# A change to a kernel

A Trainium2 kernel in raw Bass. Each change is traced through the code before it is run; then its result is given, and at the end why.

## The inputs

From the reference program:

~~~python
kernel_name = 'mk_conv_preact_d1_conv_nchw256_r2_ec796a'
_drawn_inputs = setup_inputs
def setup_inputs(seed: int=0):
    np.random.seed(seed)
    _w = jnp.asarray
    def _rec_inputs():
        import jax
        import jax.numpy as jnp
        _gk = jax.random.key(seed)
        x = -0.0002928 + 1 * jax.random.normal(jax.random.fold_in(_gk, 1), (4, 128, 32, 32), jnp.float32)
        return x
    x = _rec_inputs()
    def _L0_conv_setup():
        import jax, jax.numpy as jnp
        import numpy as np
        THRESHOLD = 10.0
        K = 24
        EPS = 1e-09
        BN_EPS = 1e-05
        key = jax.random.key(seed)
        k0, k1, k2, k3 = jax.random.split(key, 4)
        B, C, H, W = (4, 128, 32, 32)
        x = jax.random.normal(k0, (B, C, H, W), jnp.float32)
        fc_w = jax.random.normal(k1, (C, C), jnp.float32) * (1.0 / np.sqrt(C))
        fc_b = jax.random.normal(k2, (C,), jnp.float32) * 0.01
        dist_w = jax.random.normal(k3, (32, C), jnp.float32) * (1.0 / np.sqrt(C))
        bn_gamma = jnp.ones((C,), jnp.float32)
        bn_beta = jnp.zeros((C,), jnp.float32)
        return {'x': x, 'fc_w': fc_w, 'fc_b': fc_b, 'dist_w': dist_w, 'bn_gamma': bn_gamma, 'bn_beta': bn_beta}
    _L0_conv_all = _L0_conv_setup()
    _L0_conv_in = {k: v for k, v in _L0_conv_all.items() if k in ('fc_w', 'fc_b', 'dist_w', 'bn_gamma', 'bn_beta')}
    del _L0_conv_all
    return {'x': x, 'L0_conv_fc_w': _L0_conv_in['fc_w'], 'L0_conv_fc_b': _L0_conv_in['fc_b'], 'L0_conv_dist_w': _L0_conv_in['dist_w'], 'L0_conv_bn_gamma': _L0_conv_in['bn_gamma'], 'L0_conv_bn_beta': _L0_conv_in['bn_beta']}
def setup_inputs(seed=0):
    import zlib
    import numpy as np
    out = dict(_drawn_inputs(seed))
    spreads = {'L0_conv_bn_gamma': (1.0, 0.2), 'L0_conv_bn_beta': (0.0, 0.1)}
    factors = {}
    for name, (base, spread) in spreads.items():
        noise = np.random.default_rng([zlib.crc32(name.encode()), seed]).standard_normal(out[name].shape)
        drawn = base * np.exp(spread * noise) if base else spread * noise
        out[name] = jnp.asarray(drawn.astype(out[name].dtype))
    for name, factor in factors.items():
        out[name] = (out[name] * factor).astype(out[name].dtype)
    return out
~~~

## The kernel

This version passes the check below. Parts that the changes do not touch are left out, as marked.

~~~python
from contextlib import ExitStack
import concourse.bass as bass
from concourse import mybir
from concourse.alu_op_type import AluOpType as ALU
import numpy as np
ACT = mybir.ActivationFunctionType
AX = mybir.AxisListType
F32 = mybir.dt.float32
BF16 = mybir.dt.bfloat16
I32 = mybir.dt.int32
P = 128
B, C, N, E = 4, 128, 1024, 32
TILES = N // P
ALL = B * TILES
HALF = N // 2
TH = TILES // 2
PIECES = 3
NEAREST = 24
CHUNK = 64
CHUNKS = N // CHUNK
GROUP = 4
GN_EPS, BN_EPS, DEG_EPS = 1e-5, 1e-5, 1e-9
assert GN_EPS == BN_EPS
KEYS = 8
HS = TILES
SIGNS = 3
# ... lines 27 to 41 stand in the diff
SELF_MOST = 49.0
# ... lines 43 to 55 stand in the diff
    return c
def halves():
    return [(h, slice(h * HALF, (h + 1) * HALF)) for h in range(2)]
def build(nc, x, fc_wT, fc_b, dist_wide, gamma, beta, const, norm_rows, inv_rows, out):
    ctx = ExitStack()
    with ctx:
        def sb(name, shape, dt=F32):
            return ctx.enter_context(nc.sbuf_tensor(name, shape, dt))
# ... lines 64 to 67 left out
        x_sb = sb("x_sb", [P, B, N])
        xn = sb("xn", [P, B, N])
        y = xn
        cst = sb("cst", [P, C_END])
# ... lines 72 to 74 left out
        bias = sb("bias", [P, 1])
        ident_b = sb("ident_b", [P, P], BF16)
        gn_stats = sb("gn_stats", [P, B, 2, 6])
        gn_mv = sb("gn_mv", [P, B, 2])
        gn_dm = sb("gn_dm", [P, B])
        gn_q = sb("gn_q", [P, B])
        gn_nm = sb("gn_nm", [P, B])
        gn_sd = sb("gn_sd", [P, B])
# ... lines 83 to 88 stand in the diff
        nsq = sb("nsq", [P, B, TILES])
        vast = sb("vast", [P, TILES])
        noise = sb("noise", [P, B, TILES])
        x32 = sb("x32", [P, N])
        xr32 = sb("xr32", [P, N])
        xp = sb("xp", [P, 2, TILES, PIECES * C + 1], BF16)
        key = sb("key", [P, KEYS, N])
        cand = sb("cand", [P, 2, CHUNKS, 8])
# ... lines 97 to 102 stand in the diff
        H = sb("H", [P, HS, N], BF16)
        HT = sb("HT", [P, 2, TILES, N], BF16)
        cs = sb("cs", [P, B, TILES])
        picked = sb("picked", [P, 1])
        rdv = sb("rdv", [P, B, TILES])
        rde = sb("rde", [P, TILES])
        t32 = sb("t32", [P, N])
        tr32 = sb("tr32", [P, N])
# ... lines 111 to 117 stand in the diff
        pg = ps("pg", [P, 2, HALF])
        pt = ps("pt", [P, T_BANKS, HALF])
        po = ps("po", [P, 2, HALF])
# ... lines 121 to 138 stand in the diff
            if k < ALL:
# ... lines 140 to 156 stand in the diff
            sp.dma_start(cst[:, :], const).then_inc(s["const_in"], 16)
            sp.wait_ge(s["x_in0"], 32)
            sp.dma_start(x_sb[:, 1, :], x[1]).then_inc(s["x_in1"], 16)
            sp.dma_start(x_sb[:, 2:B, :], x[2:B].rearrange("b c n -> c b n")).then_inc(s["x_in23"], 16)
            def norms_out(b):
                sp.wait_ge(s["r_made"], 2 * (b + 1))
                sp.dma_start(norm_rows[b:b + 1, :], right[E:E + 1, b % 2, :]).then_inc(s["norm_out"], 16)
            def norms_in(b):
                sp.wait_ge(s["norm_out"], 16 * (b + 1))
                sp.dma_start(nsq[:, b, :], norm_rows[b, :].rearrange("(t p) -> p t", p=P),
                             allow_slow_non_contiguous=True).then_inc(s["norm_in"], 16)
            def inverse_out(b):
                sp.wait_ge(s["rdv_ready"], b + 1)
                sp.dma_start(inv_rows[b, :].rearrange("(t p) -> p t", p=P), rdv[:, b, :],
                             allow_slow_non_contiguous=True).then_inc(s["rdv_out"], 16)
            def inverse_in(b):
                if b > 1:
                    sp.wait_ge(s["o_used"], 2 * (b - 1))
                sp.wait_ge(s["rdv_out"], 16 * (b + 1))
                sp.dma_start(dvb[:, b % 2, :], inv_rows[b:b + 1, :].to_broadcast([P, N])).then_inc(s["dvb_in"], 16)
            def transpose(b, t):
                k = b * TILES + t
                if t == 0 and b > 1:
                    sp.wait_ge(s["o_ready"], 2 * (b - 1))
                sp.wait_ge(s["h_ready"], k + 1)
# ... lines 182 to 187 left out
            for b in range(B):
                for t in range(TILES):
                    transpose(b, t)
                    if b > 0 and t == 0:
                        inverse_in(b - 1)
                    if t == EMB_STEP - 1 and b + 2 < B:
# ... lines 194 to 210 stand in the diff
            group = cst[:, C_GROUP:C_GROUP + P]
# ... lines 212 to 221 stand in the diff
            def embed(b):
                p = pair["emb", b, 0]
                if b == 0:
                    pe.wait_ge(s["d_in"], 16)
                else:
                    pe.wait_ge(s["xn_ready"], b)
                for h, cols in halves():
                    if b == 0:
                        pe.wait_ge(s["xn0_ready"], h + 1)
                    bank_free(p, h)
                    pe.matmul(pg[:, h, :], dW[:, :], xn[:, b, cols], start=True, stop=False,
# ... lines 233 to 240 stand in the diff
                if b == 0:
                    pe.wait_ge(s["w_in"], 16 * 4)
                for h, _ in halves():
                    bank_free(p, h)
                    for i in range(TH):
                        n = h * HALF + i * P
                        mm = pe.matmul(pg[:, h, i * C:(i + 1) * C], xn[:, b, n:n + P], wT[:, :], start=True, stop=True,
                                       skip_group_check=True)
                    mm.then_inc(s["filled"], 1)
            def fill_key(b, t):
                p = pair["key", b, t]
                for h, cols in halves():
# ... lines 253 to 255 left out
                    if t == TH and h == 0:
                        pe.wait_ge(s["l_made"], 2 * b + 2)
                    bank_free(p, h)
                    rows = slice(h * SECOND, h * SECOND + ROWS)
# ... lines 260 to 270 stand in the diff
                    pe.wait_ge(s["x_lo"], 2 * (b + 1))
                    if b == 0:
                        pe.wait_ge(s["ones_cols"], 1)
                    if b > 0:
                        pe.wait_ge(s["t_scaled"], 2 * b)
                pe.wait_ge(s["h_ready"], k + 1)
                for j in range(TILES):
                    lhs = H[:, k % HS, j * P:(j + 1) * P]
                    at = j % T_BLOCKS * (C + 1)
                    for q in range(PIECES):
                        wide = C + 1 if q == 0 else C
                        mm = pe.matmul(pt[:, j // T_BLOCKS, at:at + wide], lhs, x_cols(b, t, q, wide),
                                       start=(t == 0 and j % T_BLOCKS == 0 and q == 0),
                                       stop=(t == TILES - 1 and q == PIECES - 1), skip_group_check=True)
                mm.then_inc(s["h_used"], 1)
            gathered = [0] * B
# ... lines 287 to 323 stand in the diff
                    for kind, bb, tt in pairs_of_step(b, t):
                        if kind == "key":
                            fill_key(bb, tt)
                        if kind == "x":
# ... lines 328 to 333 stand in the diff
                        gather(*GATHER[b, t])
                    if t == EMB_STEP and b + 2 < B:
# ... lines 336 to 346 stand in the diff
            act.dma_start(dW[:, :], dist_wide).then_inc(s["d_in"], 16)
            act.dma_start(wT[:, :], fc_wT).then_inc(s["w_in"], 16)
            act.dma_start(bias[:, :], fc_b).then_inc(s["w_in"], 16)
            act.dma_start(gb[:, 0:1], gamma).then_inc(s["w_in"], 16)
            act.dma_start(gb[:, 1:2], beta).then_inc(s["w_in"], 16)
            act.wait_ge(s["setup"], 1)
# ... lines 353 to 359 stand in the diff
                    act.wait_ge(s["filled"], 2 * p + h + 1)
                    act.activation(esq[:, cols], pg[:, h, :], ACT.Square).then_inc(s["e_sq"], 1)
            def operands(b):
                for h, cols in halves():
                    act.wait_ge(s["n_filled"], 2 * b + h + 1)
                    if b > 1:
                        act.wait_ge(s["norm_out"], 16 * (b - 1))
                    act.activation(left[:, b % 2, cols], pg[:, h, :], ACT.Identity, scale=cst[:, C_LR:C_LR + 1],
                                   bias=cst[:, C_LR + 1:C_LR + 2]).then_inc(s["l_made"], 1)
                    if b > 0:
                        act.activation(right[:, b % 2, cols], pg[:, h, :], ACT.Identity, scale=cst[:, C_LR + 2:C_LR + 3],
                                       bias=cst[:, C_LR + 3:C_LR + 4]).then_inc(s["r_made"], 1)
                for h in range(2):
                    act.wait_ge(s["l_made"], 2 * b + h + 1)
                    act.wait_ge(s["r_made"], 2 * b + h + 1)
                    act.sem_inc(s["drained"], 1)
# ... lines 376 to 388 left out
            def x_middle(b):
                for h in range(2):
                    act.wait_ge(s["x_res"], 2 * b + h + 1)
                    act.activation(x_cols(b, slice(h * TH, (h + 1) * TH), 1),
                                   xr32[:, h * HALF:(h + 1) * HALF].rearrange("p (t c) -> p t c", c=C),
                                   ACT.Copy).then_inc(s["x_mid"], 1)
            def drain_key(b, t):
                p = pair["key", b, t]
                k = b * TILES + t
                for h, cols in halves():
                    act.wait_ge(s["filled"], 2 * p + h + 1)
                    if h == 0 and k >= KEYS:
                        act.wait_ge(s["key_used"], k - KEYS + 1)
                    act.activation(key[:, k % KEYS, cols], pg[:, h, :], ACT.Copy).then_inc(s["drained"], 1)
            def mark(k):
                b, t = divmod(k, TILES)
                act.wait_ge(s["limited"], k + 1)
                if k >= SIGNS:
                    act.wait_ge(s["clipped"], k - SIGNS + 1)
                act.activation(sign[:, k % SIGNS, :], key[:, k % KEYS, :], ACT.Sign, scale=-KEY_SCALE,
                               bias=thr[:, k % THRS:k % THRS + 1], accum_out=cs[:, b, t:t + 1]).then_inc(s["signed"], 1)
            def t_high(b):
                for h, cols in halves():
                    act.wait_ge(s["t_scaled"], 2 * b + h + 1)
                    if h == 0 and b > 1:
                        act.wait_ge(s["o_ready"], 2 * (b - 1))
                    act.activation(tp[:, b % 2, 0, cols], t32[:, cols], ACT.Copy).then_inc(s["t_hi"], 1)
            def t_middle(b):
# ... lines 417 to 438 stand in the diff
                        if kind == "key":
                            drain_key(bb, tt)
                        if kind == "x":
                            drain_x(bb)
                        if kind == "emb":
                            squares(bb)
# ... lines 445 to 469 stand in the diff
            def x_tiles(a, h):
                return a[:, h * HALF:(h + 1) * HALF].rearrange("p (t c) -> p t c", c=C)
            def x_piece(b, h, q):
                return x_cols(b, slice(h * TH, (h + 1) * TH), q)
# ... lines 474 to 478 left out
            def x_low(b):
                for h in range(2):
                    pool.wait_ge(s["x_mid"], 2 * b + h + 1)
                    pool.tensor_tensor(x_piece(b, h, 2), x_tiles(xr32, h), x_piece(b, h, 1), ALU.subtract)\
                        .then_inc(s["x_lo"], 1)
            def t_residual(b):
                for h, cols in halves():
                    pool.wait_ge(s["t_hi"], 2 * b + h + 1)
                    pool.tensor_tensor(tr32[:, cols], t32[:, cols], tp[:, b % 2, 0, cols], ALU.subtract)\
                        .then_inc(s["t_res"], 1)
            def t_low(b):
                for h, cols in halves():
                    pool.wait_ge(s["t_mid"], 2 * b + h + 1)
                    pool.tensor_tensor(tp[:, b % 2, 2, cols], tr32[:, cols], tp[:, b % 2, 1, cols], ALU.subtract)\
                        .then_inc(s["t_lo"], 1)
            def residual(b, h):
                pool.wait_ge(s["o_used"], 2 * b + h + 1)
# ... lines 496 to 502 stand in the diff
                pool.tensor_scalar(H[:, k % HS, :], sign[:, k % SIGNS, :], -1.0, -0.5, ALU.add, ALU.mult)\
                    .then_inc(s["clipped"], 1)
            pool.wait_ge(s["gscale"], 2)
# ... lines 506 to 538 stand in the diff
            def signal(ins):
                chain[0] += 1
                ins.then_inc(s["step"], 1)
                return chain[0]
            def link(ins):
                dve.wait_ge(s["step"], signal(ins))
            def group_stats(a, z):
                for b in range(a, z):
                    for h in range(2):
                        ins = dve.bn_stats(gn_stats[:, b, h, :], x_sb[:, b, h * HALF:(h + 1) * HALF])
                return signal(ins)
            def group_moments(a, z):
                for b in range(a, z):
                    ins = dve.bn_aggr(gn_mv[:, b, :], gn_stats[:, b, :, :])
# ... lines 553 to 560 stand in the diff
                dve.wait_ge(s["gsd"], k + 1)
                dve.reciprocal(gn_rs[:, a:z], gn_sd[:, a:z]).then_inc(s["gscale"], 1)
            def self_noise(b):
                dve.wait_ge(s["norm_in"], 16 * (b + 1))
                link(dve.tensor_scalar(vast[:, :], nsq[:, b, :], -SELF_MOST / SELF_NOISE, LOWEST, ALU.is_lt, ALU.mult))
                link(dve.scalar_tensor_tensor(noise[:, b, :], nsq[:, b, :], SELF_NOISE, vast[:, :], ALU.mult, ALU.add))
                link(dve.tensor_scalar(noise[:, b, :], noise[:, b, :], HIGHEST, None, ALU.min))
            def candidates(k, chunks):
                if 0 in chunks:
                    dve.wait_ge(s["drained"], 2 * pair["key", k // TILES, k % TILES] + 2)
                for c in chunks:
                    ins = dve.max(cand[:, k % 2, c, :], key[:, k % KEYS, c * CHUNK:(c + 1) * CHUNK])
                if CHUNKS - 1 in chunks:
                    signal(ins)
            def limit(k):
# ... lines 576 to 580 left out
                dve.wait_ge(s["step"], chain[0])
                for r in range(3):
                    found = signal(dve.max(top[:, r, :], src))
                    ahead(4 * r, 4 * r + 2)
                    dve.wait_ge(s["step"], found)
                    if r < 2:
                        dst = cwork[:, r, :]
                        replaced = signal(dve.match_replace(dst, top[:, r, :], src, 2 * FIRST_OUT))
# ... lines 589 to 594 stand in the diff
                    read_flag(k - LAG)
# ... lines 596 to 603 stand in the diff
                under = dve.value_load(least[0:1, k % THRS:k % THRS + 1].bitcast(I32))
                with dve.If(under < UNDER_BITS):
# ... lines 606 to 608 left out
                dve.sem_inc(s["h_ready"], 1)
                dve.sem_inc(s["key_used"], 1)
            def pick(k):
# ... lines 612 to 614 left out
                def then(ins):
                    steps[0] += 1
                    ins.then_inc(s["slow_step"], 1)
                    dve.wait_ge(s["slow_step"], steps[0])
# ... lines 619 to 629 left out
                dve.sem_clear(s["slow_step"])
            def scale_t(b):
# ... lines 632 to 635 left out
                for js, banks, n in ((slice(0, full * T_BLOCKS), slice(0, full), T_BLOCKS),
                                     (slice(full * T_BLOCKS, TILES), slice(full, T_BANKS), TILES - full * T_BLOCKS)):
                    cols = pt[:, banks, C:n * (C + 1):C + 1]
                    ins = dve.tensor_scalar(rde[:, js].rearrange("p (a n) -> p a n", n=n), cols, DEG_EPS, None, ALU.max)
                link(ins)
                link(dve.reciprocal(rde[:, :], rde[:, :]))
                for h, groups in enumerate(T_GROUPS):
                    for j, n in groups:
                        blocks = pt[:, j // T_BLOCKS, j % T_BLOCKS * (C + 1):(j % T_BLOCKS + n) * (C + 1)]
                        ins = dve.tensor_tensor(t32[:, j * C:(j + n) * C].rearrange("p (j c) -> p j c", c=C),
                                                blocks.rearrange("p (j c) -> p j c", c=C + 1)[:, :, 0:C],
                                                rde[:, j:j + n].unsqueeze(2).to_broadcast([P, n, C]), ALU.mult)
                    ins.then_inc(s["t_scaled"], 1)
            def split_last_t(b):
                for h, cols in halves():
                    dve.wait_ge(s["t_hi"], 2 * b + h + 1)
                    dve.tensor_tensor(tr32[:, cols], t32[:, cols], tp[:, b % 2, 0, cols], ALU.subtract)\
                        .then_inc(s["t_res"], 1)
                for h, cols in halves():
                    dve.wait_ge(s["t_mid"], 2 * b + h + 1)
                    dve.tensor_tensor(tp[:, b % 2, 2, cols], tr32[:, cols], tp[:, b % 2, 1, cols], ALU.subtract)\
                        .then_inc(s["t_lo"], 1)
            def invert_dv(b):
# ... lines 659 to 672 stand in the diff
            dve.memset(xp[:, :, :, C:C + 1], 1.0).then_inc(s["ones_cols"], 1)
            dve.wait_ge(s["x_in0"], 32)
            dve.wait_ge(s["step"], group_stats(0, 1))
            group_moments(0, 1)
            group_scale(0, 0, 1)
            group_inverse(0, 0, 1)
            dve.wait_ge(s["gscale"], 1)
            for h, cols in halves():
# ... lines 681 to 699 stand in the diff
                    if k == TILES - 2:
                        self_noise(1)
# ... lines 702 to 734 stand in the diff
            dve.wait_ge(s["stats_done"], 1)
            link(dve.tensor_tensor(centre[:, 0:1], bn_mv[:, 0:1], bias[:, :], ALU.add))
            dve.tensor_tensor(centre[:, 1:2], bias[:, :], centre[:, 0:1], ALU.subtract)
            dve.wait_ge(s["bn_sd"], 1)
            link(dve.reciprocal(bn_s[:, 1:2], bn_s[:, 0:1]))
# ... lines 740 to 751 stand in the diff
    dist_wide = np.zeros((C, P), np.float32)
    dist_wide[:, 0:E] = np.transpose(L0_conv_dist_w)
    dist_wide[:, SECOND:SECOND + E] = np.transpose(L0_conv_dist_w)
    arrays = {
        "x": np.ascontiguousarray(x).reshape(B, C, N),
# ... lines 757 to 772 left out
~~~

## The check

Each version is built for the chip and then run in the instruction-level simulator with its race detector on. The run must end, and the outputs must be finite and agree with the reference within bounds. A version can fail by a data race, a semaphore race, a deadlock, NaN or inf, wrong values, a read of memory that it has not written, or a refusal by the build. The simulator fills memory that was never written with NaN and refuses most reads of bytes that still belong to an earlier tile.

## Change 1, to the kernel above

~~~diff
--- before.py
+++ after.py
@@ -27,15 +27,15 @@
 THRS = 4
 LAG = 2
 AHEAD = 5
-X_STEP, EMB_STEP = 3, 5
+X_STEP, EMB_STEP, EMB_FIRST = 3, 6, 1
 T_BLOCKS = HALF // (C + 1)
 T_BANKS = -(-TILES // T_BLOCKS)
-POOL_SUMS = (1, 2)
 ROWS = E + 2
 SECOND = P // 2
 LAST_IN = -float(np.nextafter(np.float32(100), np.float32(200))) / 2
 FIRST_OUT = -float(np.nextafter(np.float32(-2 * LAST_IN), np.float32(200))) / 2
-UNDER = N - 2 * NEAREST - 0.5
+FULL = N - 2 * NEAREST
+UNDER = P * FULL - 0.5
 UNDER_BITS = int(np.float32(UNDER).view(np.int32))
 KEY_SCALE = float(np.nextafter(np.float32(1), np.float32(0)))
 SELF_NOISE = 2.0 ** -11
@@ -43,13 +43,16 @@
 LOWEST = -3.0e38
 HIGHEST = -1.0e-20
 C_GROUP, C_IDENT, C_SQ, C_LR = 0, P, 2 * P, 3 * P
-C_END = C_LR + 4
+C_ONE = C_LR + 4
+C_END = C_ONE + 1
 def constants():
     c = np.zeros((P, C_END), np.float32)
     c[:, C_GROUP:C_GROUP + P] = np.kron(np.eye(P // GROUP), np.full((GROUP, GROUP), 1.0 / GROUP))
     c[:, C_IDENT:C_IDENT + P] = np.eye(P)
+    c[:, C_ONE] = 1.0
     for row in (0, SECOND):
-        c[row:row + E, C_SQ + row + E:C_SQ + row + E + 2] = -0.5
+        for copy in (0, SECOND):
+            c[row:row + E, C_SQ + copy + E:C_SQ + copy + E + 2] = -0.5
         c[row:row + E, C_LR] = c[row:row + E, C_LR + 2] = 1.0
         c[row + E, C_LR + 1] = c[row + E + 1, C_LR] = 1.0
         c[row + E, C_LR + 2] = c[row + E + 1, C_LR + 3] = 1.0
@@ -83,6 +86,7 @@
         gn_rs = sb("gn_rs", [P, B])
         eps_col = sb("eps_col", [P, 1])
         warm = sb("warm", [P, 1])
+        filler = sb("filler", [P, HALF], BF16)
         esq = sb("esq", [P, N])
         left = sb("left", [P, 2, N])
         right = sb("right", [P, 2, N])
@@ -97,6 +101,7 @@
         cwork = sb("cwork", [P, 2, CHUNKS * 8])
         top = sb("top", [P, 3, 8])
         thr = sb("thr", [P, THRS])
+        low = sb("low", [P, THRS])
         least = sb("least", [P, THRS])
         work = sb("work", [P, N])
         sign = sb("sign", [P, SIGNS, N], BF16)
@@ -111,7 +116,7 @@
         tp = sb("tp", [P, 2, PIECES, N], BF16)
         dvb = sb("dvb", [P, 2, N])
         prod = sb("prod", [P, 2, HALF])
-        bn_st = sb("bn_st", [P, B * 2, 6])
+        bn_st = sb("bn_st", [P, B * 2 + 1, 6])
         bn_mv = sb("bn_mv", [P, 2])
         centre = sb("centre", [P, 2])
         bn_s = sb("bn_s", [P, 4])
@@ -121,18 +126,19 @@
         misc = ps("misc", [P, HALF])
         names = ("const_in d_in w_in x_in0 x_in1 x_in23 out_done setup ones_cols gstat gmean gdm gvar gsd gscale "
                  "xn0_ready xn_ready filled drained e_sq n_filled l_made r_made norm_out norm_in x_hi x_res x_mid "
-                 "x_lo limited signed flagged flag_read clipped key_used h_ready h_used t_scaled t_hi t_res "
-                 "t_mid t_lo rdv_ready rdv_out dvb_in o_ready o_used y_ready step slow_step stats_done bn_sd "
-                 "bn_affine silu_done sum_dve sum_pool").split()
+                 "x_lo limited signed lowered flagged flag_read clipped key_used h_ready h_used t_scaled t_hi t_res "
+                 "t_mid t_lo rdv_ready rdv_out dvb_in spread dvb_made o_ready o_used y_ready step slow_step stats_done bn_sd "
+                 "bn_affine silu_done summed filler_set").split()
         s = {n: sem("s_" + n) for n in names}
         ht_in = [sem(f"s_ht_in{t}") for t in range(TILES)]
         def x_cols(b, t, q, wide=C):
             at = q * C + (q > 0)
             return xp[:, b % 2, t, at:at + wide]
         T_GROUPS = [[(0, 3), (3, 1)], [(4, 2), (6, 2)]]
+        g_sums = [misc, misc, po[:, 0, :]]
         block = ctx.enter_context(nc.Block())
         first_pairs = [("emb", 0, 0), ("key", 0, 0), ("key", 0, 1), ("x", 0, 0), ("key", 0, 2), ("key", 0, 3),
-                       ("emb", 1, 0), ("key", 0, 4)]
+                       ("key", 0, 4)]
         def pairs_of_step(b, t):
             got = []
             k = b * TILES + t + AHEAD
@@ -140,17 +146,26 @@
                 got.append(("key", k // TILES, k % TILES))
             if t == X_STEP and b + 1 < B:
                 got.append(("x", b + 1, 0))
+            if b == 0 and t == EMB_FIRST:
+                got.append(("emb", 1, 0))
             if t == EMB_STEP and b + 2 < B:
                 got.append(("emb", b + 2, 0))
             return got
         pair = {f: p for p, f in enumerate(first_pairs + [f for b in range(B) for t in range(TILES)
                                                            for f in pairs_of_step(b, t)])}
-        GATHER = {(b, t): (g, n) for b in range(B) for t in range(TILES) for g, n in
-                  ([(b - 1, 12)] if b == B - 1 and t >= 4 else
-                   [(b - 1, 8)] if b > 0 and t >= 4 else
-                   [(b - 2, 8)] if b > 1 and t < 2 else [])}
-        def silus_before(b, h):
-            return [1, 2, 3, 3, 4, 4, 5, 6][2 * b + h]
+        GATHER = {}
+        for b in range(1, B):
+            for t in range(3, TILES):
+                GATHER[b, t] = (b - 1, 10 if b == B - 1 and t > 3 else 8)
+            if b + 1 < B:
+                GATHER[b + 1, 0] = (b - 1, 8)
+        def parts(b):
+            return [(0, HALF), (HALF, 3 * HALF // 2), (3 * HALF // 2, N)] if b == B - 1 else [(0, HALF), (HALF, N)]
+        SILUS = [(b, a, z) for b in range(B) for a, z in ([(0, HALF), (HALF, N)] if b == 0 else
+                                                          parts(b) if b == B - 1 else [(0, N)])]
+        SUMS = [(b, a, z) for b in range(B) for a, z in parts(b)]
+        def silus_before(b, z):
+            return 1 + [sb == b and sa < z <= sz for sb, sa, sz in SILUS].index(True)
         @block.sync
         def _(sp):
             sp.dma_start(x_sb[:, 0, 0:HALF], x[0, :, 0:HALF]).then_inc(s["x_in0"], 16)
@@ -194,17 +209,12 @@
                         norms_out(b + 2)
                     if t == EMB_STEP and b + 2 < B:
                         norms_in(b + 2)
-                    if t == TILES - 1:
+                    if t == TILES - 1 and b < B - 1:
                         inverse_out(b)
-            inverse_in(B - 1)
-            sums = {"sum_dve": 0, "sum_pool": 0}
-            for b in range(B):
-                for h, cols in halves():
-                    by = "sum_pool" if h == 1 and b in POOL_SUMS else "sum_dve"
-                    sums[by] += 1
-                    sp.wait_ge(s[by], sums[by])
-                    sp.dma_start(out[b, :, cols], y[:, b, cols]).then_inc(s["out_done"], 16)
-            sp.wait_ge(s["out_done"], 16 * 2 * B)
+            for i, (b, a, z) in enumerate(SUMS):
+                sp.wait_ge(s["summed"], i + 1)
+                sp.dma_start(out[b, :, a:z], y[:, b, a:z]).then_inc(s["out_done"], 16)
+            sp.wait_ge(s["out_done"], 16 * len(SUMS))
         @block.tensor
         def _(pe):
             ident = cst[:, C_IDENT:C_IDENT + P]
@@ -212,10 +222,10 @@
             sqsum = cst[:, C_SQ:C_SQ + P]
             def group_means(k, a, z):
                 pe.wait_ge(s["gstat"], k + 1)
-                pe.matmul(misc[:, 0:z - a], group, gn_mv[:, a:z, 0], start=True, stop=True).then_inc(s["gmean"], 1)
+                pe.matmul(g_sums[k][:, 0:z - a], group, gn_mv[:, a:z, 0], start=True, stop=True).then_inc(s["gmean"], 1)
             def group_variances(k, a, z):
                 pe.wait_ge(s["gdm"], k + 1)
-                pe.matmul(misc[:, B:B + z - a], group, gn_q[:, a:z], start=True, stop=True).then_inc(s["gvar"], 1)
+                pe.matmul(g_sums[k][:, B:B + z - a], group, gn_q[:, a:z], start=True, stop=True).then_inc(s["gvar"], 1)
             def bank_free(p, h):
                 if p > 0:
                     pe.wait_ge(s["drained"], 2 * (p - 1) + h + 1)
@@ -233,8 +243,9 @@
                               skip_group_check=True).then_inc(s["filled"], 1)
             def norms(b):
                 for h, cols in halves():
+                    rows = slice(h * SECOND, h * SECOND + E)
                     pe.wait_ge(s["e_sq"], 2 * b + h + 1)
-                    pe.matmul(pg[:, h, :], sqsum, esq[:, cols], start=False, stop=True,
+                    pe.matmul(pg[:, h, :], sqsum[rows, :], esq[rows, cols], start=False, stop=True,
                               skip_group_check=True).then_inc(s["n_filled"], 1)
             def fill_x(b):
                 p = pair["x", b, 0]
@@ -260,11 +271,11 @@
                     pe.matmul(pg[:, h, :], left[rows, b % 2, t * P:(t + 1) * P], right[rows, b % 2, cols],
                               start=True, stop=True).then_inc(s["filled"], 1)
             def flag(k):
-                pe.wait_ge(s["signed"], k + 1)
+                pe.wait_ge(s["lowered"], k + 1)
                 if k > 0:
                     pe.wait_ge(s["flag_read"], k)
-                pe.matmul(misc[0:1, 0:P], cs[:, k // TILES, k % TILES:k % TILES + 1], ident, start=True, stop=True)\
-                    .then_inc(s["flagged"], 1)
+                pe.matmul(misc[0:1, 0:1], low[:, k % THRS:k % THRS + 1], cst[:, C_ONE:C_ONE + 1], start=True,
+                          stop=True).then_inc(s["flagged"], 1)
             def scatter(k):
                 b, t = divmod(k, TILES)
                 if t == 0:
@@ -287,37 +298,58 @@
             def gather(b, n):
                 banks = pg if b == B - 1 else po
                 for i in range(gathered[b], gathered[b] + n):
-                    h, q, j = i // (PIECES * TILES), i // TILES % PIECES, i % TILES
+                    part, q, j = i // (PIECES * TILES), i // TILES % PIECES, i % TILES
+                    a, z = parts(b)[part]
                     if i == 0:
                         for t in range(TILES):
                             pe.wait_ge(ht_in[t], 16 * (b + 1))
                         if b == B - 1:
                             pe.wait_ge(s["drained"], 2 * len(pair))
                     if q == 0 and j == 0 and 0 < b < B - 1:
-                        pe.wait_ge(s["o_used"], 2 * (b - 1) + h + 1)
-                    if h == 0 and j % TH == 0:
+                        pe.wait_ge(s["o_used"], 2 * (b - 1) + part + 1)
+                    if part == 0 and j % TH == 0:
                         pe.wait_ge(s[("t_hi", "t_mid", "t_lo")[q]], 2 * b + j // TH + 1)
-                    mm = pe.matmul(banks[:, h, :], tp[:, b % 2, q, j * C:(j + 1) * C],
-                                   HT[:, b % 2, j, h * HALF:(h + 1) * HALF],
-                                   start=(j == 0 and q == 0), stop=(j == TILES - 1 and q == PIECES - 1))
+                    mm = pe.matmul(banks[:, a // HALF, a % HALF:a % HALF + z - a], tp[:, b % 2, q, j * C:(j + 1) * C],
+                                   HT[:, b % 2, j, a:z], start=(j == 0 and q == 0),
+                                   stop=(j == TILES - 1 and q == PIECES - 1), skip_group_check=True)
                     if q == PIECES - 1 and j == TILES - 1:
                         mm.then_inc(s["o_ready"], 1)
                 gathered[b] += n
+            def spread_inverse(b):
+                pe.wait_ge(s["rdv_ready"], b + 1)
+                for h in range(2):
+                    pe.wait_ge(s["o_used"], 2 * (b - 1) + h + 1)
+                    for i in range(TH):
+                        t = h * TH + i
+                        mm = pe.matmul(po[:, h, i * P:(i + 1) * P], rdv[:, b, t:t + 1].to_broadcast([P, P]), ident,
+                                       start=True, stop=True, skip_group_check=True)
+                    mm.then_inc(s["spread"], 1)
+            def keep_busy(n):
+                for i in range(n):
+                    pe.matmul(po[:, i % 2, :], filler[:, 0:P], filler[:, :], start=True, stop=True,
+                              skip_group_check=True)
+            pe.wait_ge(s["filler_set"], 1)
+            keep_busy(12)
             pe.wait_ge(s["const_in"], 16)
             group_means(0, 0, 1)
+            keep_busy(2)
             group_variances(0, 0, 1)
+            keep_busy(4)
             embed(0)
             norms(0)
+            group_means(1, 1, 2)
+            keep_busy(3)
             fill_key(0, 0)
+            group_variances(1, 1, 2)
             fill_key(0, 1)
-            group_means(1, 1, B)
+            keep_busy(2)
             fill_x(0)
             fill_key(0, 2)
-            group_variances(1, 1, B)
+            keep_busy(3)
             fill_key(0, 3)
-            embed(1)
-            norms(1)
+            keep_busy(3)
             fill_key(0, 4)
+            keep_busy(3)
             for b in range(B):
                 for t in range(TILES):
                     k = b * TILES + t
@@ -328,6 +360,10 @@
                             fill_x(bb)
                         if kind == "emb":
                             embed(bb)
+                    if k == EMB_FIRST:
+                        norms(1)
+                    if k <= LAG:
+                        keep_busy(3)
                     if k > LAG:
                         scatter(k - LAG - 1)
                     if (b, t) in GATHER:
@@ -336,11 +372,16 @@
                         norms(b + 2)
                     if k > 0:
                         flag(k - 1)
+                    if k == 2:
+                        group_means(2, 2, B)
+                    if k == 3:
+                        group_variances(2, 2, B)
             scatter(ALL - 3)
             flag(ALL - 1)
             scatter(ALL - 2)
             scatter(ALL - 1)
-            gather(B - 1, 2 * PIECES * TILES)
+            spread_inverse(B - 1)
+            gather(B - 1, len(parts(B - 1)) * PIECES * TILES)
         @block.scalar
         def _(act):
             act.dma_start(x_sb[:, 0, HALF:N], x[0, :, HALF:N]).then_inc(s["x_in0"], 16)
@@ -353,7 +394,7 @@
             act.activation(warm[:, :], eps_col[:, :], ACT.Sqrt)
             def group_sd(k, a, z):
                 act.wait_ge(s["gvar"], k + 1)
-                act.activation(gn_sd[:, a:z], misc[:, B:B + z - a], ACT.Sqrt, bias=eps_col[:, :]).then_inc(s["gsd"], 1)
+                act.activation(gn_sd[:, a:z], g_sums[k][:, B:B + z - a], ACT.Sqrt, bias=eps_col[:, :]).then_inc(s["gsd"], 1)
             def squares(b):
                 p = pair["emb", b, 0]
                 for h, cols in halves():
@@ -417,22 +458,26 @@
                 for h, cols in halves():
                     act.wait_ge(s["t_res"], 2 * b + h + 1)
                     act.activation(tp[:, b % 2, 1, cols], tr32[:, cols], ACT.Copy).then_inc(s["t_mid"], 1)
+            def spread_copy(b):
+                for h, cols in halves():
+                    act.wait_ge(s["spread"], h + 1)
+                    act.activation(dvb[:, b % 2, cols], po[:, h, :], ACT.Copy).then_inc(s["dvb_made"], 1)
             group_sd(0, 0, 1)
             squares(0)
             operands(0)
             drain_key(0, 0)
+            group_sd(1, 1, 2)
             drain_key(0, 1)
             drain_x(0)
             drain_key(0, 2)
-            group_sd(1, 1, B)
+            x_middle(0)
             drain_key(0, 3)
-            x_middle(0)
-            squares(1)
-            operands(1)
             drain_key(0, 4)
             for b in range(B):
                 for t in range(TILES):
                     k = b * TILES + t
+                    if k == 4:
+                        group_sd(2, 2, B)
                     if k > 0:
                         mark(k - 1)
                     for kind, bb, tt in pairs_of_step(b, t):
@@ -445,25 +490,24 @@
                             operands(bb)
                     if t == X_STEP + 1 and b + 1 < B:
                         x_middle(b + 1)
+                    if b > 0 and t == 2:
+                        t_high(b - 1)
                     if b > 0 and t == 3:
-                        t_high(b - 1)
-                    if b > 0 and t == 4:
                         t_middle(b - 1)
             mark(ALL - 1)
             t_high(B - 1)
             t_middle(B - 1)
+            spread_copy(B - 1)
             act.wait_ge(s["stats_done"], 1)
             act.activation(bn_s[:, 0:1], bn_mv[:, 1:2], ACT.Sqrt, bias=eps_col[:, :]).then_inc(s["bn_sd"], 1)
             act.wait_ge(s["bn_affine"], 1)
-            for b in range(B):
-                for h, cols in halves() if b in (0, B - 1) else [(0, slice(0, N))]:
-                    act.activation(y[:, b, cols], y[:, b, cols], ACT.Silu, scale=bn_s[:, 2:3],
-                                   bias=bn_s[:, 3:4]).then_inc(s["silu_done"], 1)
+            for b, a, z in SILUS:
+                act.activation(y[:, b, a:z], y[:, b, a:z], ACT.Silu, scale=bn_s[:, 2:3],
+                               bias=bn_s[:, 3:4]).then_inc(s["silu_done"], 1)
         @block.gpsimd
         def _(pool):
+            pool.memset(filler[:, :], 1.0).then_inc(s["filler_set"], 1)
             pool.memset(eps_col[:, :], GN_EPS).then_inc(s["setup"], 1)
-            pool.wait_ge(s["const_in"], 16)
-            pool.tensor_copy(ident_b[:, :], cst[:, C_IDENT:C_IDENT + P]).then_inc(s["setup"], 1)
             def normalise(b):
                 pool.tensor_scalar(xn[:, b, :], x_sb[:, b, :], gn_nm[:, b:b + 1], gn_rs[:, b:b + 1],
                                    ALU.add, ALU.mult).then_inc(s["xn_ready"], 1)
@@ -496,7 +540,12 @@
                 pool.tensor_tensor(y[:, b, h * HALF:(h + 1) * HALF], prod[:, h, :], xn[:, b, h * HALF:(h + 1) * HALF],
                                    ALU.add).then_inc(s["y_ready"], 1)
             def adjacency(k):
+                b, t = divmod(k, TILES)
                 pool.wait_ge(s["signed"], k + 1)
+                if k >= THRS:
+                    pool.wait_ge(s["flagged"], k - THRS + 1)
+                pool.tensor_scalar(low[:, k % THRS:k % THRS + 1], cs[:, b, t:t + 1], float(FULL), -float(N), ALU.min,
+                                   ALU.max).then_inc(s["lowered"], 1)
                 if k >= HS:
                     pool.wait_ge(s["h_used"], k - HS + 1)
                     pool.wait_ge(ht_in[k % HS], 16 * (k // HS))
@@ -506,33 +555,34 @@
             pool.wait_ge(s["x_in1"], 16)
             normalise(1)
             x_residual(0)
-            pool.wait_ge(s["x_in23"], 16)
-            normalise(2)
             x_low(0)
-            normalise(3)
+            pool.wait_ge(s["const_in"], 16)
+            pool.tensor_copy(ident_b[:, :], cst[:, C_IDENT:C_IDENT + P]).then_inc(s["setup"], 1)
             for b in range(B):
                 for t in range(TILES):
                     k = b * TILES + t
                     if k > 0:
                         adjacency(k - 1)
+                    if k == EMB_STEP - 1:
+                        pool.wait_ge(s["gscale"], 3)
+                        pool.wait_ge(s["x_in23"], 16)
+                        normalise(2)
+                    if k == EMB_STEP:
+                        normalise(3)
                     if t == X_STEP and b + 1 < B:
                         x_residual(b + 1)
                     if t == X_STEP + 1 and b + 1 < B:
                         x_low(b + 1)
+                    if b > 0 and t == 2:
+                        t_residual(b - 1)
                     if b > 0 and t == 3:
-                        t_residual(b - 1)
-                    if b > 0 and t == 4:
                         t_low(b - 1)
-                    if b > 1 and t == 0:
-                        residual(b - 2, 0)
-                    if b > 1 and t == 3:
+                    if b > 0 and t == 6:
+                        residual(b - 1, 0)
+                    if b > 1 and t == 1:
                         residual(b - 2, 1)
             adjacency(ALL - 1)
-            for h in range(2):
-                residual(B - 2, h)
-            for b in POOL_SUMS:
-                pool.wait_ge(s["silu_done"], silus_before(b, 1))
-                pool.tensor_tensor(y[:, b, HALF:N], y[:, b, HALF:N], x_sb[:, b, HALF:N], ALU.add).then_inc(s["sum_pool"], 1)
+            residual(B - 2, 1)
         @block.vector
         def _(dve):
             chain = [0]
@@ -553,8 +603,8 @@
                 ins.then_inc(s["gstat"], 1)
             def group_scale(k, a, z):
                 dve.wait_ge(s["gmean"], k + 1)
-                dve.tensor_tensor(gn_dm[:, a:z], gn_mv[:, a:z, 0], misc[:, 0:z - a], ALU.subtract)
-                link(dve.tensor_scalar(gn_nm[:, a:z], misc[:, 0:z - a], -1.0, None, ALU.mult))
+                dve.tensor_tensor(gn_dm[:, a:z], gn_mv[:, a:z, 0], g_sums[k][:, 0:z - a], ALU.subtract)
+                link(dve.tensor_scalar(gn_nm[:, a:z], g_sums[k][:, 0:z - a], -1.0, None, ALU.mult))
                 link(dve.tensor_tensor(gn_q[:, a:z], gn_dm[:, a:z], gn_dm[:, a:z], ALU.mult))
                 dve.tensor_tensor(gn_q[:, a:z], gn_q[:, a:z], gn_mv[:, a:z, 1], ALU.add).then_inc(s["gdm"], 1)
             def group_inverse(k, a, z):
@@ -589,6 +639,8 @@
                         ahead(4 * r + 2, 4 * r + 4)
                         dve.wait_ge(s["step"], replaced)
                         src = dst
+                if k == 0:
+                    self_noise(0)
                 dve.tensor_scalar(thr[:, k % THRS:k % THRS + 1], top[:, 2, 7:8], LAST_IN, noise[:, b, t:t + 1],
                                   ALU.max, ALU.min).then_inc(s["limited"], 1)
                 if k >= LAG:
@@ -596,8 +648,7 @@
                 ahead(10, CHUNKS)
             def read_flag(k):
                 dve.wait_ge(s["flagged"], k + 1)
-                dve.tensor_reduce(least[0:1, k % THRS:k % THRS + 1], misc[0:1, 0:P], AX.X, ALU.min)\
-                    .then_inc(s["flag_read"], 1)
+                dve.tensor_copy(least[0:1, k % THRS:k % THRS + 1], misc[0:1, 0:1]).then_inc(s["flag_read"], 1)
             def release(k):
                 dve.wait_ge(s["flag_read"], k + 1)
                 dve.wait_ge(s["clipped"], k + 1)
@@ -659,14 +710,19 @@
                 link(dve.tensor_scalar(rdv[:, b, :], cs[:, b, :], -0.5, N / 2, ALU.mult, ALU.add))
                 link(dve.tensor_scalar(rdv[:, b, :], rdv[:, b, :], DEG_EPS, None, ALU.max))
                 dve.reciprocal(rdv[:, b, :], rdv[:, b, :]).then_inc(s["rdv_ready"], 1)
-            def out_half(b, h):
-                dve.wait_ge(s["o_ready"], 2 * b + h + 1)
+            def out_part(b, i):
+                a, z = parts(b)[i]
+                dve.wait_ge(s["o_ready"], 2 * b + i + 1)
                 if b > 0:
-                    dve.wait_ge(s["y_ready"], 2 * (b - 1) + h + 1)
-                dve.wait_ge(s["dvb_in"], 16 * (b + 1))
+                    dve.wait_ge(s["y_ready"], 2 * (b - 1) + a // HALF + 1)
+                if b < B - 1:
+                    dve.wait_ge(s["dvb_in"], 16 * (b + 1))
+                else:
+                    dve.wait_ge(s["dvb_made"], a // HALF + 1)
                 banks = pg if b == B - 1 else po
-                dve.tensor_tensor(prod[:, h, :], banks[:, h, :], dvb[:, b % 2, h * HALF:(h + 1) * HALF],
-                                  ALU.mult).then_inc(s["o_used"], 1)
+                dve.tensor_tensor(prod[:, a // HALF, a % HALF:a % HALF + z - a],
+                                  banks[:, a // HALF, a % HALF:a % HALF + z - a], dvb[:, b % 2, a:z], ALU.mult)\
+                    .then_inc(s["o_used"], 1)
             def y_stats(b, h):
                 dve.wait_ge(s["y_ready"], 2 * b + h + 1)
                 return dve.bn_stats(bn_st[:, 2 * b + h, :], y[:, b, h * HALF:(h + 1) * HALF])
@@ -681,19 +737,16 @@
                 dve.tensor_scalar(xn[:, 0, cols], x_sb[:, 0, cols], gn_nm[:, 0:1], gn_rs[:, 0:1], ALU.add, ALU.mult)\
                     .then_inc(s["xn0_ready"], 1)
             dve.wait_ge(s["x_in1"], 16)
-            group_stats(1, 2)
+            dve.wait_ge(s["step"], group_stats(1, 2))
+            group_moments(1, 2)
             for h, cols in halves():
                 dve.wait_ge(s["n_filled"], h + 1)
                 dve.wait_ge(s["l_made"], h + 1)
                 dve.tensor_scalar(right[:, 0, cols], pg[:, h, :], cst[:, C_LR + 2:C_LR + 3], cst[:, C_LR + 3:C_LR + 4],
                                   ALU.mult, ALU.add).then_inc(s["r_made"], 1)
-            dve.wait_ge(s["x_in23"], 16)
-            dve.wait_ge(s["step"], group_stats(2, B))
-            group_moments(1, B)
+            group_scale(1, 1, 2)
             candidates(0, range(CHUNKS))
-            group_scale(1, 1, B)
-            self_noise(0)
-            group_inverse(1, 1, B)
+            group_inverse(1, 1, 2)
             for b in range(B):
                 for t in range(TILES):
                     k = b * TILES + t
@@ -702,33 +755,42 @@
                     if b > 0 and b + 1 < B and t == TILES - 1:
                         self_noise(b + 1)
                     limit(k)
+                    if k == 0:
+                        dve.wait_ge(s["x_in23"], 16)
+                        dve.wait_ge(s["step"], group_stats(2, B))
+                        group_moments(2, B)
+                    if k == 2:
+                        group_scale(2, 2, B)
+                    if k == 4:
+                        group_inverse(2, 2, B)
                     if k >= LAG:
                         release(k - LAG)
                     if b > 0 and t == LAG - 1:
                         invert_dv(b - 1)
                     if b > 0 and t == LAG:
                         scale_t(b - 1)
-                    if b > 0 and t == TILES - 1:
-                        out_half(b - 1, 0)
-                    if b > 1 and t == 2:
-                        out_half(b - 2, 1)
-                    if b > 1 and t == 4:
+                    if b > 0 and t == 6:
+                        out_part(b - 1, 0)
+                    if b > 1 and t == 1:
+                        out_part(b - 2, 1)
+                    if b > 1 and t == 3:
                         y_stats(b - 2, 0)
                         y_stats(b - 2, 1)
             for k in range(ALL - LAG, ALL):
                 read_flag(k)
                 release(k)
             invert_dv(B - 1)
-            out_half(B - 2, 1)
+            out_part(B - 2, 1)
             scale_t(B - 1)
             split_last_t(B - 1)
             for h in range(2):
                 y_stats(B - 2, h)
-            for h, cols in halves():
-                out_half(B - 1, h)
-                dve.wait_ge(s["o_used"], 2 * B - 1 + h)
-                link(dve.tensor_tensor(y[:, B - 1, cols], prod[:, h, :], xn[:, B - 1, cols], ALU.add))
-                ins = dve.bn_stats(bn_st[:, 2 * (B - 1) + h, :], y[:, B - 1, cols])
+            for i, (a, z) in enumerate(parts(B - 1)):
+                out_part(B - 1, i)
+                dve.wait_ge(s["o_used"], 2 * (B - 1) + i + 1)
+                link(dve.tensor_tensor(y[:, B - 1, a:z], prod[:, a // HALF, a % HALF:a % HALF + z - a],
+                                       xn[:, B - 1, a:z], ALU.add))
+                ins = dve.bn_stats(bn_st[:, 2 * (B - 1) + i, :], y[:, B - 1, a:z])
             link(ins)
             dve.bn_aggr(bn_mv[:, :], bn_st[:, :, :]).then_inc(s["stats_done"], 1)
             dve.wait_ge(s["w_in"], 16 * 4)
@@ -740,12 +802,9 @@
             link(dve.tensor_tensor(bn_s[:, 2:3], bn_s[:, 1:2], gb[:, 0:1], ALU.mult))
             link(dve.tensor_tensor(bn_s[:, 0:1], bn_s[:, 2:3], centre[:, 1:2], ALU.mult))
             dve.tensor_tensor(bn_s[:, 3:4], gb[:, 1:2], bn_s[:, 0:1], ALU.add).then_inc(s["bn_affine"], 1)
-            for b in range(B):
-                for h, cols in halves():
-                    if h == 0 or b not in POOL_SUMS:
-                        dve.wait_ge(s["silu_done"], silus_before(b, h))
-                        dve.tensor_tensor(y[:, b, cols], y[:, b, cols], x_sb[:, b, cols], ALU.add)\
-                            .then_inc(s["sum_dve"], 1)
+            for b, a, z in SUMS:
+                dve.wait_ge(s["silu_done"], silus_before(b, z))
+                dve.tensor_tensor(y[:, b, a:z], y[:, b, a:z], x_sb[:, b, a:z], ALU.add).then_inc(s["summed"], 1)
 def kernel(x, L0_conv_fc_w, L0_conv_fc_b, L0_conv_dist_w, L0_conv_bn_gamma, L0_conv_bn_beta):
     import concourse.bacc as bacc
     from concourse.bass_utils import run_bass_kernel_spmd
~~~

### Trace

1. Hunks in order.
 - Constants: `EMB_STEP` 5→6, new `EMB_FIRST`, `FULL`, `UNDER`, `C_ONE`; `C_SQ` gets both copies per row block.
 - Buffers: `filler`, `low`, `bn_st` with 9 entries.
 - Semaphores: `lowered`, `spread`, `dvb_made`, `summed`, `filler_set`; `g_sums` puts group sum 2 in `po[:, 0, :]`.
 - Tables: `first_pairs` loses emb 1; new `GATHER`, `parts`, `SILUS`, `SUMS`.
 - SP: no inverse DMA for batch 3; outputs follow `SUMS`.
 - PE: norms with 32 rows, one-element flag, gather by parts, `spread_inverse`, `keep_busy`, split group sums.
 - ACT: `group_sd` moved, t_high/t_middle one step earlier, `spread_copy`.
 - Pool: `filler` memset, late normalise 2 and 3, `low`, residual steps moved.
 - DVE: `self_noise(0)` inside limit(0), group work at k = 0, 2, 4, `out_part`, a three-part tail.

2. Flag arithmetic. FULL = 1024 − 48 = 976. `low` is cs clamped to [−1024, 976], so a clean tile sums to 128·976 = 124928 and UNDER is 124927.5, both exact in fp32. One row with an extra neighbour drops the sum by at least 1. A negative sum has a negative int pattern, still below `UNDER_BITS`. `low` is written before `lowered`, and PE waits `lowered` k+1. Slot reuse at k=4 waits `flagged` ≥ 1, the read of slot 0. Closed.

3. Norms: `sqsum[rows, :]` with rows 0–31 or 64–95 now carries −0.5 into columns 32, 33, 96 and 97. `dist_wide` duplicates the 32 embeddings, so either row block gives the full sum to both copies. Halves use different banks of `pg`, and `embed` wrote all 128 columns with start=True first. Closed.

4. Are the early group sums safe in `misc`? Means 1 on PE follow `embed(0)`, which waits `xn0_ready`; DVE makes that after `gscale`, after ACT's `group_sd(0)`. Variances 1 wait `gdm` 2, after DVE's mean reads. flag(0) waits `lowered` 1, behind ACT's mark(0), which follows `group_sd(1)` in ACT's strict FIFO. Closed.

5. Group sum 2 sits in `po` bank 0. The last early `keep_busy` is in PE step 2, before `group_means(2, 2, B)`. DVE reads at k=2, variances wait `gdm` 3, ACT reads at k=4. The first `gather(0)` is at (1,3), k=11, behind `t_hi`, which ACT increments after `group_sd(2)`. Closed.

6. Does the delayed work form a cycle? DVE k=2 waits `gmean` 3 from PE step 2. That step needs flag(1), hence `lowered` 2 from mark(1), hence limited 2: all earlier than DVE's release(0). PE step 3 needs `h_ready` 1, from DVE k=2 afterwards. ACT step 4 waits `gvar` 3 from PE step 3; DVE k=4 then gets `gsd` 3. Pool step 5 waits `gscale` 3 and normalises 2, and PE step 6 embeds it. The early SP norm transfers lie in left-out lines, so their exact order is not established; the printed chain has no cycle.

7. Pair order: PE and ACT both take emb0, key00, key01, x0, key02, key03, key04, then key05 in step 0, and key06 followed by emb1 in step 1. `drained` waits therefore still name the right fills. operands(2) overwrites `left[:, 0]` at step 6, after key(0,7) was filled at step 2 and drained. Closed.

8. Gather counts. Batch 0: (1,3) to (1,7) give 40 and (2,0) gives 8, total 48 = 2·3·8. Batch 1 is alike. Batch 2: 8 + 4·10 = 48. Part 0 of batch 0 completes at i=23, step 13; DVE reads at k=14. Part 1 completes at k=16; DVE reads at k=17. Batch 1 waits `o_used` 1 and 2 before reusing the banks. Closed.

9. `spread_inverse(3)`: lhsT is rdv broadcast over 128 columns, rhs the identity, so out[m, n] = rdv[n]. `po` half h waits `o_used` 5 + h; ACT copies bank 0 after `spread` 1 while PE writes bank 1. `dvb[:, 1]`'s last reader was out_part(1, 1), before `o_used` 6 on DVE. Closed.

10. The tail of batch 3: `parts(3)` is (0,512), (512,768), (768,1024). In `pg`, part 0 is bank 0, part 1 is bank 1 columns 0–255, part 2 is bank 1 columns 256–511. One bank is 512 fp32, so parts 1 and 2 share a bank on all partitions. Does anything hold PE between them?

11. PE runs `gather(B - 1, 72)`. For i = 24..47 it writes bank 1 columns 0–255; at i=47 `mm.then_inc(s["o_ready"], 1)` makes `o_ready` 8. At i=48, q=0 and j=0, but `if q == 0 and j == 0 and 0 < b < B - 1` is false for b=3. `if part == 0 and j % TH == 0` is false too. The ht_in and drained waits are under i == 0. So i=48 follows with no wait and 24 matmuls write columns 256–511 of bank 1.

12. DVE, in `out_part(3, 1)`, waits `o_ready` 2·3+1+1 = 8, `y_ready` 6 and `dvb_made` 2, then reads `pg[:, 1, 0:256]`. Its release is the increment after which PE begins part 2. Nothing orders that read before PE's writes at i = 48..71, nor after them, since `o_ready` 9 is only waited for by part 2. The bytes are disjoint, but the Trainium skill's PSUM page says TensorE writing while VectorE reads one bank × quadrant collides even at disjoint columns, raising PSUM_COLLISION.

13. Could earlier DVE work push the read past part 2? `out_part(3, 0)` waits `o_ready` 7, a full 24 matmuls earlier, followed only by one add and one bn_stats on 512 columns. No wait enforces such a delay, so the conflict stays unordered whatever the timing.

14. Remaining tail: bn entries are 6, 7, 8 with counts 512, 256, 256; bn_aggr must weight by count, on which the Trainium skill does not say. `silus_before(1, 512)` gives 3, the third Silu, and batch 3 gives 5, 6, 7. Nine output DMAs match nine `summed` increments. The `prod` waits use `a // HALF`, giving `y_ready` 5, 6, 6. No fault there.

15. Weighing: the schedule, counts and arithmetic close as far as printed. The one open fault is PE writing part 2 in `pg` bank 1 while DVE reads part 1 of that bank, with no ordering in either direction. The forecast is a PSUM bank conflict in the last batch's gather; the doubt is whether the detector counts disjoint columns of one bank.

Verdict before the run: it fails with a data race (chance of passing: 27 in 100).

### Result

The version failed with a data race.

~~~text
PsumBankConflict: PSUM bank conflict (core 0): DVE READ(pg) and the earlier PE WRITE(pg) both use PSUM bank 1, partitions 0-31, and nothing orders them: the earlier instruction is PE instruction #1180 and engine DVE is only synchronized with PE instructions through #1159.
Prior Instruction I-1640 :  PE Matmult out=[dt.float32@pg_set+768:[[1024, 128], [1, 256]]] in=[dt.bfloat16@HT_set+13056:[[16384, 128], [1, 256]], dt.bfloat16@tp_set+5632:[[6144, 128], [1, 128]]] start_tensor_calc=False stop_tensor_calc=False tile_size=(128, 128) tile_position=(0, 0) 
Current Instruction I-4619 : DVE TensorTensor wait:S[s_dvb_made]>=2 out=[dt.float32@prod_set+512:[[1024, 128], [1, 256]]] in=[dt.float32@pg_set+512:[[1024, 128], [1, 256]], dt.float32@dvb_set+1536:[[2048, 128], [1, 256]]] op=AluOpType.mult  update:S[s_o_used]++1
~~~

## Trying a fix

Step 12 of the trace found this fault. PE instruction #1180 writes `pg` at offset 768, which is part 2; the DVE product reads offset 512, part 1, in the same bank 1. DVE is synchronized only through #1159. Part 2 needs a bank without a live reader: `misc`, idle after the last flag.

~~~diff
--- before.py
+++ after.py
@@ -162,4 +162,10 @@
         def parts(b):
             return [(0, HALF), (HALF, 3 * HALF // 2), (3 * HALF // 2, N)] if b == B - 1 else [(0, HALF), (HALF, N)]
+        def o_cols(b, i):
+            a, z = parts(b)[i]
+            if i == 2:
+                return misc[:, 0:z - a]
+            banks = pg if b == B - 1 else po
+            return banks[:, a // HALF, a % HALF:a % HALF + z - a]
         SILUS = [(b, a, z) for b in range(B) for a, z in ([(0, HALF), (HALF, N)] if b == 0 else
                                                           parts(b) if b == B - 1 else [(0, N)])]
@@ -297,5 +303,4 @@
             gathered = [0] * B
             def gather(b, n):
-                banks = pg if b == B - 1 else po
                 for i in range(gathered[b], gathered[b] + n):
                     part, q, j = i // (PIECES * TILES), i // TILES % PIECES, i % TILES
@@ -310,5 +315,5 @@
                     if part == 0 and j % TH == 0:
                         pe.wait_ge(s[("t_hi", "t_mid", "t_lo")[q]], 2 * b + j // TH + 1)
-                    mm = pe.matmul(banks[:, a // HALF, a % HALF:a % HALF + z - a], tp[:, b % 2, q, j * C:(j + 1) * C],
+                    mm = pe.matmul(o_cols(b, part), tp[:, b % 2, q, j * C:(j + 1) * C],
                                    HT[:, b % 2, j, a:z], start=(j == 0 and q == 0),
                                    stop=(j == TILES - 1 and q == PIECES - 1), skip_group_check=True)
@@ -720,7 +725,6 @@
                 else:
                     dve.wait_ge(s["dvb_made"], a // HALF + 1)
-                banks = pg if b == B - 1 else po
                 dve.tensor_tensor(prod[:, a // HALF, a % HALF:a % HALF + z - a],
-                                  banks[:, a // HALF, a % HALF:a % HALF + z - a], dvb[:, b % 2, a:z], ALU.mult)\
+                                  o_cols(b, i), dvb[:, b % 2, a:z], ALU.mult)\
                     .then_inc(s["o_used"], 1)
             def y_stats(b, h):
~~~

Parts 0, 1 and 2 of the last batch now occupy three banks, so PE no longer writes the bank that DVE reads. The last `read_flag` precedes `t_scaled` on DVE, and the gather waits for `t_hi` behind it, so `misc` is free. No space or semaphore count changes. The remaining risk is the unequal counts in `bn_aggr` or a fault in the tail that the stop hid; both seem small. Chance of passing: 88 in 100.

The patched version passed the check.

The pass confirms that the third part in `misc` removes the shared bank; it was not run on a chip. The patch cures the fault and gives up no overlap: PE can still run the third part while DVE reads the second. `misc` is kept free by waits that PE makes for other reasons: `rdv_ready` in `spread_inverse` and `t_hi` in the gather both come from work behind DVE's last `read_flag`. The gather has no wait on `flag_read`, so a change to those waits must look at `misc` again. The run found the unequal `bn_aggr` counts within bounds. The printed parts of batches 0 to 2 fill one bank each, so no other place needs mending.

## Why change 1 failed

The deciding rule is the Trainium skill's PSUM page: two engines on one bank × quadrant at once collide, even at disjoint columns, with wrong data and error 1004. A chip run in which the two overlap would be harmed. The kernel before the change gathered the last batch by halves, one bank each, so the half being written never shared the bank being read.

The trace in hindsight. The forecast was right. Steps 10 to 12 decided it. The result settles step 15's doubt, since the detector does count disjoint columns of one bank. Step 14's doubt about `bn_aggr` with counts 512, 256, 256 is settled for the simulator by the patched version, which keeps that split. Step 6 rested partly on left-out lines for the early norm transfers; the patched version keeps that schedule and passes.

To carry over. When an accumulation output is cut into parts smaller than a PSUM bank and each part is released by its own semaphore increment, check whether the next part's matmuls can write, with no wait between, the bank × quadrant that the consumer is still reading.
